# A change to a kernel

A Trainium2 kernel in raw Bass for eight cores. Each change is traced through the code before it is run; then its result is given, and at the end why.

## The inputs

The reference program's inputs, by name, type and shape, before any split over the cores:

~~~text
L0_attn_x: float32 [2, 4096, 2048]
L0_attn_w_dq: float32 [2048, 128]
L0_attn_gamma_q: float32 [128]
L0_attn_w_uq: float32 [128, 2048]
L0_attn_w_dkv: float32 [2048, 192]
L0_attn_gamma_kv: float32 [128]
L0_attn_w_ukv: float32 [128, 1280]
L0_attn_w_o: float32 [4096, 2048]
L0_ffn_w_up: float32 [4096, 2048]
L0_ffn_w_down: float32 [2048, 4096]
~~~

## The kernel

This version passes the check below. Parts that the changes do not touch are left out, as marked.

~~~python
import contextlib
import numpy as np
import ml_dtypes
import concourse.bass as bass
import concourse.mybir as mybir
from concourse.bass_utils import run_bass_kernel_spmd
F32 = mybir.dt.float32
BF16 = mybir.dt.bfloat16
I32 = mybir.dt.int32
AF = mybir.ActivationFunctionType
ALU = mybir.AluOpType
AX = mybir.AxisListType
BFD = ml_dtypes.bfloat16
B, S, D = 2, 4096, 2048
H, NKV = 16, 4
# ... lines 16 to 19 left out
EPS = 1e-5
CSC = float(1.0 / np.sqrt(128.0))
P = 128
NCH = 8
OWN = 8
IFF = 2 * D
NPC = 64
class Counts:
    def __init__(self, at=None):
        self.known = at
        self.at = {}
        self.n = {}
    def up(self, sem, *name, by=1):
        self.n[sem] = self.n.get(sem, 0) + by
        if name:
            self.at[(sem,) + name] = self.n[sem]
    def __call__(self, sem, *name):
        if self.known is None:
            return 1
        return self.known[(sem,) + name]
    def now(self, sem):
        return self.n.get(sem, 0)
# ... lines 42 to 47 left out
def attention_pairs():
    pairs = []
    for i in range(OWN):
        for g in range(NKV):
# ... lines 52 to 54 left out
            for kt in range(0, 4 * i, 2):
                runs.append(([(kt, 0, 0, 512), (kt + 1, 0, 512, 512)], False))
            for r, (tiles, diag) in enumerate(runs):
                pairs.append(Pair(n, tiles, diag, r == 0, r == len(runs) - 1))
# ... lines 59 to 62 left out
SUM_AT = {}
for _k in range(48):
    _at = 20 + 16 * _k // 3
    while _at in SUM_AT or PAIRS[_at].diag:
        _at += 1
    SUM_AT[_at] = _k
STREAM = [("x", k) for k in range(32)]
# ... lines 70 to 80 stand in the diff
    LAND[_it] = 16 * _uses[_s]
RING_END = {s: [it for it in STREAM[:N5] if SLOT[it] == s][-1] for s in (3, 4)}
def build_program():
    first = Counts()
    _write(first)
    second = Counts(first.at)
    return _write(second)
def _write(c):
    nc = bass.Bass("TRN2", target_bir_lowering=False,
                   detect_race_conditions=False)
    def din(name, shape, dtype=F32):
        return nc.dram_tensor(name, list(shape), dtype,
                              kind="ExternalInput").ap()
    x_pc = din("x_pc", (32, P, D))
    x_own = din("x_own", (OWN * P, D))
# ... lines 96 to 101 left out
    w_pc = din("w_pc", (NPC, P, D))
# ... lines 103 to 106 left out
    ropeQ = din("ropeQ", (P, OWN * 64))
# ... lines 108 to 112 left out
    out_own = nc.dram_tensor("out_own", [OWN * P, D], F32,
                             kind="ExternalOutput").ap()
    x1_dram = nc.dram_tensor("x1_dram", [4 * P, D], F32,
                             kind="Internal").ap()
    top = contextlib.ExitStack()
    def sem(name):
        return top.enter_context(nc.semaphore(name))
    with top:
# ... lines 121 to 125 left out
        def at(name, cols, dtype, off, rows=P):
            return nc.alloc_sbuf_tensor_at(name, [rows, cols], dtype, offset=off)
        R_W = region(65536)
        R_Q = region(32768)
        R_Y = region(32768)
        R_R = region(24576)
        R_K = region(32768)
        R_I = region(16384)
        R_S = region(4096)
# ... lines 135 to 140 stand in the diff
        E = [at(f"e{i}", 1024, BF16, R_Y + 24576 + 2048 * i) for i in range(3)]
        wuvb = at("wuvb", 8 * CKV, BF16, R_Y + 24576 + 6144)
        o_ = R_W
        xT = [at(f"xT{i}", D, BF16, o_ + 4096 * i) for i in range(6)]
        wdkvb = at("wdkvb", 16 * 192, BF16, o_ + 24576)
        wdqb = at("wdqb", D, BF16, o_ + 30720)
        wuqb = at("wuqb", D, BF16, o_ + 34816)
        qtok = at("qtok", D, BF16, o_ + 38912)
        rkt = [at(f"rkt{i}", 512, F32, o_ + 43008 + 2048 * i) for i in range(2)]
        rqt = at("rqt", OWN * 64, F32, o_ + 47104)
# ... lines 151 to 166 left out
        ksq = at("ksq", D, BF16, R_I)
        qsq = at("qsq", D, BF16, R_I + 4096)
        wuqf = at("wuqf", D, F32, R_I + 8192)
        wuvf = at("wuvf", 8 * CKV, F32, R_S)
        Wp = [at(f"wp{h}", D, BF16, R_W + 4096 * h) for h in range(H)]
        wob = [at(f"wob{i}", D, BF16, R_I + 4096 * i) for i in range(4)]
        Ob = [at(f"ob{i}", 512, BF16, R_S + 1024 * i) for i in range(2)]
        dg = [at(f"dg{i}", 512, BF16, R_S + 2048 + 1024 * i) for i in range(2)]
        hb = [at(f"hb{q}", IFF, BF16, R_W + 8192 * q) for q in range(OWN)]
        y2 = [at(f"y2_{t}", D, F32, R_Y + 8192 * t) for t in range(4)]
        y2 += [at(f"y2_{t + 4}", D, F32, R_Q + 8192 * t) for t in range(4)]
        yt = [at(f"yt{i}", D, F32, R_K + 16384 + 8192 * i) for i in range(2)]
        y1 = y2[0:4] + [yt[t % 2] for t in range(4)]
        xqT = [at(f"xqT{t}", D, BF16, R_Q + 4096 * t) for t in range(OWN)]
        wq = [at(f"wq{i}", D, BF16, R_K + 4096 * i) for i in range(8)]
        ints = [at(f"ints{i}", D, I32, R_I + 8192 * i) for i in range(2)]
        rl = [at(f"rl{i}", 512, F32, R_S + 2048 * i) for i in range(2)]
        def small(name, cols, dtype=F32):
            nbytes = cols * (2 if dtype == BF16 else 4)
            return at(name, cols, dtype, region((nbytes + 31) // 32 * 32))
        iden = small("iden", P, BF16)
        onesb = small("onesb", P, BF16)
        onesf = small("onesf", P)
        maskb = small("maskb", 32, BF16)
        wsum = small("wsum", NPC)
        wt = small("wt", 4)
        bsA = small("bsA", 60)
        mvA = small("mvA", 20)
        km = small("km", 8)
        qm = small("qm", 8)
        kmx = small("kmx", 1)
        rt = small("rt", 8)
        ex = small("ex", 32)
# ... lines 200 to 206 stand in the diff
        mv1 = small("mv1", OWN * 2)
        bst = small("bst", OWN * 24)
        bst1 = bst
        assert end[0] <= nc.sbuf_usable_end, end[0] - nc.sbuf_usable_end
        ps = top.enter_context(nc.psum_tensor("ps", [P, 4096], F32))
        psb = ps.bitcast(BF16)
        def bank(b):
            return ps[:, b * 512:(b + 1) * 512]
        def bankb(b):
            return psb[:, b * 1024:(b + 1) * 1024]
# ... lines 217 to 223 stand in the diff
        out_stored = sem("out_stored")
        pe1, dve1, act1, pool1 = sem("pe_kv"), sem("dve_kv"), sem("act_kv"), sem("pool_kv")
        pe2, dve2, act2, pool2 = sem("pe_att"), sem("dve_att"), sem("act_att"), sem("pool_att")
        pe3, dve3, act3, pool3 = sem("pe_out"), sem("dve_out"), sem("act_out"), sem("pool_out")
        pe4_, dve4_, act4_, pool4_ = sem("ffn_pe"), sem("ffn_dve"), sem("ffn_act"), sem("ffn_pool")
        NCONST, NWTS = 12 * 16, 2 * 16
        def order(oc):
# ... lines 231 to 233 left out
            else:
                for half in range(2):
                    for q in range(OWN):
                        yield q, half
        T_AFTER_UP = {4: 0, 6: 1}
        T_AFTER_DOWN = {(0, 0): 2, (0, 1): 3, (2, 0): 4, (2, 1): 5, (4, 0): 6, (4, 1): 7}
        def consumed(e, item):
            kind, k = item
            if kind == "x":
                e.wait_ge(pool1, c("pool1", "x", k))
            elif kind == "wo":
                e.wait_ge(pool2, c("pool2", "wo", k))
            elif kind == "ws" and k < 48:
                e.wait_ge(dve2, c("dve2", "ws", k))
            elif kind == "ws":
                e.wait_ge(act3, c("act3", "ws", k))
            else:
                e.wait_ge(pool4_, c("pool", "wq", k))
        def landed(e, item):
            e.wait_ge(ring_landed[SLOT[item]], LAND[item])
        with nc.Block() as blk:
            @blk.sync
            def _(s):
                sources = {"x": x_pc, "wo": wo_pc, "ws": w_pc, "wf": w_pc}
                def piece(item):
                    if PRIOR[item]:
                        consumed(s, PRIOR[item])
                    s.dma_start(out=ring[SLOT[item]][:], in_=sources[item[0]][item[1]]
                                ).then_inc(ring_landed[SLOT[item]], 16)
                def residual(t):
                    s.dma_start(out=y1[t][:], in_=x_own[t * P:(t + 1) * P, :]).then_inc(xres_landed[t], 16)
                for item in STREAM[:N5]:
                    piece(item)
                consumed(s, RING_END[3])
# ... lines 268 to 302 stand in the diff
                s.wait_ge(out_stored, 16 * OWN)
            @blk.gpsimd
            def _(p):
                p.dma_start(out=wdkvb[:], in_=wdkv_t).then_inc(wts, 16)
                p.dma_start(out=wdqb[:], in_=wdq_t).then_inc(wts, 16)
                for n in range(32):
                    landed(p, ("x", n))
                    if n >= 4:
                        p.wait_ge(pe1, c("pe1", "x", n - 4))
                    src = ring[SLOT[("x", n)]]
# ... lines 313 to 320 left out
                for n in range(32):
# ... lines 322 to 324 left out
                    elif n == 0:
                        p.wait_ge(pe1, c("pe1", "qn", NCH - 1))
                    p.tensor_copy(wob[n % 4][:], ring[SLOT[("wo", n)]][:]).then_inc(pool2, 1)
                    c.up("pool2", "wo", n)
                def clip(n):
                    if n >= 8:
                        p.wait_ge(pe4_, c("pe", "w", n - 8))
                    elif n == 4:
                        p.wait_ge(dve3, c("dve3", "xint", 7))
                        p.wait_ge(spilled[2], 16)
                        p.wait_ge(spilled[3], 16)
                    p.wait_ge(dve4_, c("dve", "wint", n))
                    p.tensor_scalar(wq[n % 8][:], ringi[SLOT[("wf", n)]][:], 1.0, -1.0,
                                    op0=ALU.min, op1=ALU.max).then_inc(pool4_, 1)
                    c.up("pool", "wq", n)
                for t in range(OWN):
                    p.wait_ge(dve3, c("dve3", "xint", t))
                    p.wait_ge(pe3, c("pe3", "out", t, 3))
# ... lines 343 to 365 stand in the diff
                def main(r, k):
                    at0 = (r % 2) * 1024
                    if r == 0 and k == 0:
                        e.wait_ge(wts, NWTS)
                    if r >= 2 and k == 0:
                        e.wait_ge(dve1, c("dve1", "z", r - 2))
                    n = 4 * r + k
# ... lines 373 to 386 left out
                def turn(r):
# ... lines 388 to 393 left out
                    for j in range(4):
                        e.transpose(bankb(4)[:, j * P:(j + 1) * P], zt[:, (4 * r + j) * P:(4 * r + j + 1) * P], iden[:])
                        e.transpose(psb[64:128, 4 * 1024 + 512 + j * P:4 * 1024 + 512 + (j + 1) * P],
                                    krb[:, j * 64:(j + 1) * 64], iden[:])
                    e.transpose(bankb(7)[:, 0:P], cqb[:], iden[:]).then_inc(pe1, 1)
                    c.up("pe1", "T", r)
                def knope(r):
# ... lines 401 to 403 left out
                    e.matmul(bank(5), wukb[:, 0:128], zT[:], start=True, stop=True)
                    e.matmul(bank(6), wukb[:, 128:256], zT[:], start=True, stop=True).then_inc(pe1, 1)
                    c.up("pe1", "kn", r)
                def uq(r):
                    e.wait_ge(dve1, c("dve1", "cqT", r))
                    e.matmul(bank(7), cqT[:], wuqb[:, 1536:2048], start=True, stop=True)
                    e.wait_ge(act1, c("act1", "kn", r))
                    e.wait_ge(dve1, c("dve1", "kr", r))
                    for k in range(3):
                        i = e.matmul(bank(4 + k), cqT[:], wuqb[:, k * 512:(k + 1) * 512], start=True, stop=True)
                    i.then_inc(pe1, 1)
                    c.up("pe1", "uq", r)
                def knorm(r):
                    e.wait_ge(dve1, c("dve1", "qrope", r))
                    e.wait_ge(act1, c("act1", "ksq", r))
                    for g in range(NKV):
                        i = e.matmul(bank(7), selb[:, 3 - g:131 - g], ksq[:, g * 512:(g + 1) * 512], start=g == 0, stop=g == 3)
                    i.then_inc(pe1, 1)
                    c.up("pe1", "kn2", r)
                def qturn(r):
                    e.wait_ge(act1, c("act1", "uq", r, 2))
                    for h in range(H):
                        i = e.transpose(bankb(5 + h // 8)[:, h % 8 * P:(h % 8 + 1) * P], qtok[:, h * P:(h + 1) * P], iden[:])
                    i.then_inc(pe1, 1)
                    c.up("pe1", "qT", r)
                def qnorm(r):
                    e.wait_ge(act1, c("act1", "qsq", r))
                    for g in range(NKV):
                        i = e.matmul(bank(5), selb[:, 3 - g:131 - g], qsq[:, g * 512:(g + 1) * 512], start=g == 0, stop=g == 3)
# ... lines 433 to 451 left out
                e.matmul(bank(4)[:, 0:32], onesf[0:4, :], ex[0:4, :], start=True, stop=True).then_inc(pe1, 1)
# ... lines 453 to 493 left out
                def sums(n):
# ... lines 495 to 497 left out
                    for b in range(4):
                        i = e.matmul(bank(7)[:, b:b + 1], Ob[n % 2][0:1, b * P:(b + 1) * P], onesb[0:1, 0:1],
# ... lines 500 to 502 left out
                def spread(n):
                    e.wait_ge(dve2, c("dve2", "dg", n))
                    e.matmul(bank(7), onesb[:], dg[n % 2][:], start=True, stop=True).then_inc(pe2, 1)
# ... lines 506 to 526 left out
                def out(t, k):
                    if t:
                        e.wait_ge(dve3, c("dve3", "y", t - 1, k))
                    elif k == 0:
# ... lines 531 to 533 left out
                    for h in range(H):
                        i = e.matmul(bank(k), Q4[t][:, h * P:(h + 1) * P], Wp[h][:, k * 512:(k + 1) * 512],
# ... lines 536 to 538 left out
                def xturn(t):
                    e.wait_ge(pool3, c("pool3", "xq", t))
                    if t:
                        e.wait_ge(dve3, c("dve3", "xT", t - 1))
                        e.wait_ge(act3, c("act3", "xT", t - 1))
                    else:
                        e.wait_ge(dve3, c("dve3", "su"))
                    for half in range(2):
                        for b in range(8):
                            dc = half * 8 + b
                            i = e.transpose(bankb(6 + half)[:, b * P:(b + 1) * P], xqT[t][:, dc * P:(dc + 1) * P], iden[:])
                        i.then_inc(pe3, 1)
                        c.up("pe3", "xT", t, half)
                for t in range(OWN):
                    for k in range(4):
                        out(t, k)
                        if t == 0 and k == 0:
                            e.wait_ge(dve3, c("dve3", "wtu"))
                            e.matmul(bank(7)[:, 0:2], onesf[:], wt[:, 0:2], start=True, stop=True).then_inc(pe3, 1)
                            c.up("pe3", "su")
                        if k == 0 and t >= 2:
                            xturn(t - 2)
# ... lines 561 to 572 stand in the diff
                            e.wait_ge(act4_, c("act", "hT", q - 1, 3))
                        for b in range(8):
                            k = r * 8 + b
                            i = e.transpose(bankb(bnk)[:, b * P:(b + 1) * P], hb[q][:, k * P:(k + 1) * P], iden[:])
                        i.then_inc(pe4_, 1)
                        c.up("pe", "hT", q, r)
                def matmuls(q, act_of, chunk, start, stop, last, *name):
                    for k in range(16):
                        n = chunk * 4 + k // 4
                        if k % 4 == 0:
                            e.wait_ge(pool4_, c("pool", "wq", n))
                        i = e.matmul(bank(q), act_of(k), wq[n % 8][:, k % 4 * 512:(k % 4 + 1) * 512],
                                     start=start and k == 0, stop=stop and k == 15)
                        if last and k % 4 == 3 and k < 15:
                            i.then_inc(pe4_, 1)
                            c.up("pe", "w", n)
                    i.then_inc(pe4_, 1)
                    c.up("pe", *name)
                    if last:
# ... lines 592 to 598 stand in the diff
                        if q < 4:
                            e.wait_ge(dve3, c("dve3", "y", 7, q))
                        elif q == 6:
                            e.wait_ge(dve3, c("dve3", "xT", 7))
# ... lines 603 to 618 stand in the diff
                        if ic == 7 and q in T_AFTER_UP:
                            hturn(T_AFTER_UP[q])
                for oc in range(4):
                    for q, half in order(oc):
                        if half == 0 and oc:
                            e.wait_ge(dve4_, c("dve", "y", oc - 1, q))
                        elif half == 0:
                            e.wait_ge(act4_, c("act", "hT", q, 3))
                            e.wait_ge(dve4_, c("dve", "hT", q, 2))
                        matmuls(q, lambda k: hb[q][:, (half * 16 + k) * P:(half * 16 + k + 1) * P],
                                8 + oc * 2 + half, half == 0, half == 1, q == 7, "down", oc, q, half)
                        if oc == 0 and (q, half) in T_AFTER_DOWN:
                            hturn(T_AFTER_DOWN[(q, half)])
            @blk.vector
            def _(v):
# ... lines 634 to 636 left out
                def own1():
                    v.wait_ge(dve1, c.now("dve1"))
                v.wait_ge(consts, NCONST)
                done1(v.tensor_scalar(wukb[:], wukf[:], gkc[:], None, op0=ALU.mult))
                done1(v.tensor_scalar(wuqb[:], wuqf[:], gqc[:], None, op0=ALU.mult))
                w3 = ap3(wuvf, 0, [[1024, P], [P, 8], [1, P]])
                done1(v.tensor_tensor(w3, w3, ap3(gbc, 0, [[P, P], [0, 8], [1, P]]), op=ALU.mult))
# ... lines 644 to 646 left out
                done1(v.tensor_tensor(ap3(wuvb, 0, [[1024, P], [P, 8], [1, P]]), w3,
                                      ap3(gw0, 0, [[8, P], [1, 8], [0, P]]), op=ALU.subtract), "weights")
                def norm(r):
# ... lines 650 to 661 left out
                    done1(v.tensor_scalar(var, var, float(EPS), None, op0=ALU.add), "var", r)
                    rk = rkt[r % 2]
                    v.wait_ge(rk_landed[r % 2], 16 * (r // 2 + 1))
                    done1(v.tensor_tensor(ap3(kt1, 0, [[256, P], [128, 2], [64, 2], [1, 64]]),
                                          ap3(ps, at0 + P, [[4096, P], [512, 2], [192, 2], [1, 64]]),
                                          ap3(rk, 0, [[512, P], [128, 2], [64, 2], [1, 64]]), op=ALU.mult))
                    for odd in range(2):
                        done1(v.tensor_tensor(ap3(kt2, odd, [[256, P], [128, 2], [64, 2], [2, 32]]),
                                              ap3(ps, at0 + P + 1 - odd, [[4096, P], [512, 2], [192, 2], [2, 32]]),
                                              ap3(rk, 256 + odd, [[512, P], [128, 2], [64, 2], [2, 32]]), op=ALU.mult))
# ... lines 672 to 674 left out
                    done1(v.tensor_tensor(krb[:], kt1[:], kt2[:], op=ALU.add), "krope", r)
                    v.wait_ge(act1, c("act1", "rstd", r))
                    for k, o_ in enumerate(spots):
                        dst = zt[:, (4 * r + k) * P:(4 * r + k + 1) * P] if k < 4 else cqb[:]
                        done1(v.tensor_scalar(dst, ps[:, o_:o_ + P], mvA[:, 2 * k:2 * k + 1], mvA[:, 2 * k + 1:2 * k + 2],
                                              op0=ALU.subtract, op1=ALU.mult), *(("z", r) if k == 4 else ()))
# ... lines 681 to 749 left out
                def weigh(n):
# ... lines 751 to 754 left out
                    done2(v.reciprocal(r_, bank(7)[:, 0:4]))
                    v.wait_ge(dve2, c.now("dve2"))
                    if n >= 2:
                        v.wait_ge(pe2, c("pe2", "bc", n - 2))
                    done2(v.tensor_tensor(ap3(dg[n % 2], 0, [[512, P], [P, 4], [1, P]]),
                                          ap3(iden, 0, [[P, P], [0, 4], [1, P]]),
                                          ap3(rec, n % 2 * 4, [[8, P], [1, 4], [0, P]]), op=ALU.mult), "dg", n)
                def normed(n):
                    v.wait_ge(pe2, c("pe2", "bc", n))
                    v.wait_ge(dve2, c("dve2", "o", n))
                    done2(v.tensor_tensor(Q4[n // 4][:, n % 4 * 512:(n % 4 + 1) * 512], Ob[n % 2][:], bank(7), op=ALU.mult),
                          "ot", n)
                def wunit(u):
                    v.wait_ge(pe2, c("pe2", "wunit", u))
                    done2(v.tensor_copy(Wp[u // 4][:, u % 4 * 512:(u % 4 + 1) * 512], bank(6)), "wp", u)
                def wsums(k):
                    item = ("ws", k)
                    landed(v, item)
                    done2(v.tensor_reduce(wsum[:, k:k + 1], ring[SLOT[item]][:], axis=AX.X, op=ALU.add,
                                          apply_absolute_value=True), "ws", k)
# ... lines 775 to 790 left out
                def done3(ins, *name):
                    ins.then_inc(dve3, 1)
                    c.up("dve3", *name)
                def own3():
                    v.wait_ge(dve3, c.now("dve3"))
                def done(ins, *name):
                    ins.then_inc(dve4_, 1)
                    c.up("dve", *name)
                def scale(out, k, dn, own):
                    dn(v.tensor_scalar(sc[:, k:k + 1], out, float(EPS), None, op0=ALU.max))
                    own()
                    dn(v.reciprocal(sc[:, 16 + k:17 + k], sc[:, k:k + 1]))
                    own()
                def wint(n):
                    landed(v, ("wf", n))
                    s_ = SLOT[("wf", n)]
                    done(v.tensor_scalar(ringi[s_][:], ring[s_][:], (rsupv if n < 32 else rsdnv)[:], None, op0=ALU.mult),
                         "wint", n)
                def wmean(which, s, rs, dn, own, *name):
                    dn(v.tensor_scalar(s[:], bank(7)[:, 0:1], 1.0 / float(IFF * D), float(EPS), op0=ALU.mult, op1=ALU.max))
                    own()
                    dn(v.reciprocal(rs[:], s[:]), *name)
                    own()
                def xcopy(t):
                    v.wait_ge(pe3, c("pe3", "xT", t, 0))
# ... lines 816 to 821 stand in the diff
                    for k in range(4):
                        cols = y1[t][:, k * 512:(k + 1) * 512]
                        v.wait_ge(pe3, c("pe3", "out", t, k))
                        v.wait_ge(xres_landed[t], 16)
                        done3(v.tensor_tensor(cols, bank(k), cols, op=ALU.add), "y", t, k)
                        own3()
                        done3(v.bn_stats(bst1[:, t * 24 + k * 6:t * 24 + k * 6 + 6], cols))
                        if t == 0 and k == 1:
                            v.wait_ge(pe3, c("pe3", "su"))
                            wmean("su", supv, rsupv, done3, own3, "su")
                        if k == 1 and t >= 2:
                            xcopy(t - 2)
                    own3()
                    m_, r_ = mv1[:, 2 * t:2 * t + 1], mv1[:, 2 * t + 1:2 * t + 2]
                    done3(v.bn_aggr(mv1[:, 2 * t:2 * t + 2], bst1[:, t * 24:t * 24 + 24]))
                    own3()
                    done3(v.tensor_scalar(r_, r_, float(EPS), None, op0=ALU.add), "var", t)
                    v.wait_ge(act3, c("act3", "rstd", t))
                    done3(v.tensor_scalar(y1[t][:], y1[t][:], m_, r_, op0=ALU.subtract, op1=ALU.mult), "x1", t)
                    own3()
                    done3(v.tensor_reduce(sc[:, 32 + t:33 + t], y1[t][:], axis=AX.X, op=ALU.max, apply_absolute_value=True))
                    own3()
                    scale(sc[:, 32 + t:33 + t], t, done3, own3)
                    if t >= 2:
# ... lines 846 to 886 stand in the diff
                        v.wait_ge(res_landed[q - 4], 16)
                    cols = y2[q][:, oc * 512:(oc + 1) * 512]
# ... lines 889 to 915 stand in the diff
                            down(oc, q)
                        for n in wint_after.get((oc, q), ()):
                            wint(n)
                        if oc == 3:
                            own()
                            done(v.bn_aggr(mv[:, q * 2:q * 2 + 2], bst[:, q * 24:q * 24 + 24]))
                            own()
                            done(v.tensor_scalar(mv[:, q * 2 + 1:q * 2 + 2], mv[:, q * 2 + 1:q * 2 + 2], float(EPS), None,
                                                 op0=ALU.add), "mv", q)
                            v.wait_ge(act4_, c("act", "rstd", q))
                            own()
                            done(v.tensor_scalar(y2[q][:], y2[q][:], mv[:, q * 2:q * 2 + 1], mv[:, q * 2 + 1:q * 2 + 2],
                                                 op0=ALU.subtract, op1=ALU.mult), "out", q)
            @blk.scalar
            def _(a):
# ... lines 931 to 942 left out
                def rstd(r):
# ... lines 944 to 946 left out
                    a.wait_ge(act1, c.now("act1"))
                    done1(a.activation(var, var, AF.Exp, scale=-0.5), "rstd", r)
                def qcopy(r):
                    a.wait_ge(pe1, c("pe1", "qT", r))
                    done1(a.activation(Q4[r][:, 1024:2048], bankb(6), AF.Copy))
                    a.wait_ge(act1, c.now("act1"))
# ... lines 953 to 956 left out
                def keys(r):
                    a.wait_ge(pe1, c("pe1", "kn", r))
                    for odd in range(2):
                        done1(a.activation(ap3(Kf, r * D + odd * 512, [[NCH * D, 64], [1024, 2], [1, 512]]),
                                           ap3(ps, 5 * 512, [[4096, 64], [512, 2], [1, 512]], 64 * odd), AF.Copy),
                              *(("kn", r) if odd else ()))
                    a.wait_ge(act1, c.now("act1"))
# ... lines 964 to 967 left out
                def queries(r):
# ... lines 969 to 971 left out
                    for k in range(3):
                        done1(a.activation(ap3(qtok, 32 * k, [[D, P], [P, H], [1, 32]]),
                                           ap3(ps, (4 + k) * 512, [[4096, P], [32, H], [1, 32]]), AF.Copy), "uq", r, k)
# ... lines 975 to 988 left out
                a.wait_ge(act1, c.now("act1"))
                done1(a.activation(rt[0:4, :], rt[0:4, :], AF.Exp, scale=0.5), "root")
                a.wait_ge(dve1, c("dve1", "negB"))
                for k, p_ in enumerate(PAIRS):
# ... lines 993 to 996 left out
                    a.activation(E[k % 3][:, 0:p_.width], ps[:, at0:at0 + p_.width], AF.Exp, scale=CSC,
                                 bias=negB[:, p_.n:p_.n + 1]).then_inc(act2, 1)
                    c.up("act2", "exp", k)
                def done3(ins, *name):
                    ins.then_inc(act3, 1)
                    c.up("act3", *name)
                def wsums(k):
                    item = ("ws", k)
                    landed(a, item)
                    done3(a.activation(ring[SLOT[item]][:], ring[SLOT[item]][:], AF.Abs, accum_out=wsum[:, k:k + 1]), "ws", k)
# ... lines 1007 to 1013 stand in the diff
                    if t >= 2:
                        xcopy(t - 2)
                    r_ = mv1[:, 2 * t + 1:2 * t + 2]
                    a.wait_ge(dve3, c("dve3", "var", t))
                    done3(a.activation(r_, r_, AF.Ln))
                    a.wait_ge(act3, c.now("act3"))
                    done3(a.activation(r_, r_, AF.Exp, scale=-0.5), "rstd", t)
                    for k in rest.get(t, ()):
                        wsums(k)
                    if t >= 4:
                        a.wait_ge(dve3, c("dve3", "x1", t))
                        a.dma_start(out=x1_dram[(t - 4) * P:(t - 3) * P, :], in_=y1[t][:]).then_inc(spilled[t - 4], 16)
                xcopy(6)
                xcopy(7)
                def done(ins, *name):
                    ins.then_inc(act4_, 1)
                    c.up("act", *name)
                def relu(ic, q):
                    k = ic * OWN + q
# ... lines 1033 to 1052 stand in the diff
                    done(a.activation(var, var, AF.Ln))
                    a.wait_ge(act4_, c.now("act"))
                    done(a.activation(var, var, AF.Exp, scale=-0.5), "rstd", q)
    return nc
def _own_rows(cc):
    return (512 * np.arange(OWN)[:, None] + 4 * np.arange(P)[None, :] + cc).reshape(-1)
def _host_inputs(inputs, core):
# ... lines 1060 to 1066 left out
    up = np.asarray(inputs["L0_ffn_w_up"], np.float32)
# ... lines 1068 to 1075 left out
    own = _own_rows(cc)
    cols = np.concatenate([96 * np.arange(H)[:, None] + 32 * k + np.arange(32)[None, :] for k in range(3)]
# ... lines 1078 to 1094 left out
    tq = np.stack([Cq[own], Sq[own]]).reshape(2, OWN, P, QR).transpose(2, 1, 0, 3).reshape(P, OWN * 64)
# ... lines 1096 to 1099 left out
    return {
        "x_pc": x_pc,
        "x_own": np.ascontiguousarray(xs[own]),
        "wdq_t": np.ascontiguousarray(w_dq.reshape(16, P, CQ).transpose(1, 0, 2).reshape(P, 16 * CQ)),
        "wdkv_t": np.ascontiguousarray(w_dkv.reshape(16, P, CKV + KR).transpose(1, 0, 2).reshape(P, 16 * (CKV + KR))),
        "wuq_p": np.ascontiguousarray(w_uq[:, cols]),
# ... lines 1106 to 1129 left out
~~~

## The check

Each version is built for the chip and then run in the instruction-level simulator with its race detector on. The run must end, and the outputs must be finite and agree with the reference within bounds. A version can fail by a data race, a semaphore race, a deadlock, NaN or inf, wrong values, a read of memory that it has not written, or a refusal by the build. The simulator fills memory that was never written with NaN and refuses most reads of bytes that still belong to an earlier tile.

## Change 1, to the kernel above

~~~diff
--- before.py
+++ after.py
@@ -70,11 +70,22 @@
 for k in range(16):
     STREAM += [("wo", 2 * k), ("ws", 3 * k), ("wo", 2 * k + 1), ("ws", 3 * k + 1), ("ws", 3 * k + 2)]
 N5 = len(STREAM)
-STREAM += [("ws", k) for k in range(48, 64)] + [("wf", k) for k in range(NPC)]
+for k in range(48, 64):
+    STREAM.append(("ws", k))
+    if k in (53, 56, 59, 62):
+        STREAM.append(("wf", (k - 53) // 3))
+STREAM += [("wf", k) for k in range(4, NPC)]
+N3 = STREAM.index(("wf", 7))
 SLOT, LAND, PRIOR = {}, {}, {}
-_uses, _user = [0] * 5, [None] * 5
+_uses, _user = [0] * 7, [None] * 7
+_last3 = [(p - N5) % 3 for p in range(N3 - 3, N3)]
 for _p, _it in enumerate(STREAM):
-    _s = _p % 5 if _p < N5 else (_p - N5) % 3
+    if _p < N5:
+        _s = _p % 5
+    elif _p < N3:
+        _s = (_p - N5) % 3
+    else:
+        _s = ([5, 6] + _last3)[(_p - N3) % 5]
     SLOT[_it], PRIOR[_it] = _s, _user[_s]
     _uses[_s] += 1
     _user[_s] = _it
@@ -135,6 +146,7 @@
         Q4 = [at(f"q4_{i}", D, BF16, R_Q + 4096 * i) for i in range(OWN)]
         ring = [at(f"ring{i}", D, F32, R_R + 8192 * i) for i in range(3)]
         ring += [at(f"ring{i + 3}", D, F32, R_Y + 8192 * i) for i in range(2)]
+        ring += [at(f"ring{i + 5}", D, F32, R_I + 8192 * i) for i in range(2)]
         ringi = [r.bitcast(I32) for r in ring]
         Kf = at("kf", NCH * D, BF16, R_K)
         zt = at("zt", S, BF16, R_Y + 16384)
@@ -200,7 +212,8 @@
         negB = small("negB", 32)
         rec = small("rec", 8)
         supv, rsupv, sdnv, rsdnv = small("supv", 1), small("rsupv", 1), small("sdnv", 1), small("rsdnv", 1)
-        srow1, srow2 = small("srow1", OWN), small("srow2", OWN)
+        sq1, sq127, srow2 = small("sq1", OWN), small("sq127", OWN), small("srow2", OWN)
+        up128, dn128 = small("up128", 1), small("dn128", 1)
         hm = small("hm", OWN * 8)
         sc = small("sc", 48)
         mv = small("mv", OWN * 2)
@@ -217,7 +230,7 @@
         consts = sem("consts_landed")
         wts = sem("weights_landed")
         rk_landed = [sem(f"rk_landed{i}") for i in range(2)]
-        ring_landed = [sem(f"ring_landed{i}") for i in range(5)]
+        ring_landed = [sem(f"ring_landed{i}") for i in range(7)]
         xres_landed = [sem(f"xres_landed{t}") for t in range(OWN)]
         spilled = [sem(f"x1_spilled{t}") for t in range(4)]
         res_landed = [sem(f"res_landed{t}") for t in range(4)]
@@ -268,35 +281,22 @@
                 consumed(s, RING_END[4])
                 residual(0)
                 residual(1)
-                for k in (48, 49):
-                    piece(("ws", k))
+                for item in STREAM[N5:N5 + 2]:
+                    piece(item)
                 s.wait_ge(pe2, c("pe2", "pv", len(PAIRS) - 1))
                 s.wait_ge(pe2, c("pe2", "wunit", 63))
                 residual(2)
                 residual(3)
-                for k in range(50, 54):
-                    piece(("ws", k))
+                for item in STREAM[N5 + 2:N5 + 6]:
+                    piece(item)
                 residual(4)
                 residual(5)
-                for k in range(54, 64):
-                    piece(("ws", k))
-                piece(("wf", 0))
-                piece(("wf", 1))
-                s.wait_ge(dve3, c("dve3", "xint", 4))
-                s.wait_ge(spilled[0], 16)
-                residual(6)
-                piece(("wf", 2))
-                s.wait_ge(dve3, c("dve3", "xint", 5))
-                s.wait_ge(spilled[1], 16)
-                residual(7)
-                for k in range(3, 39):
-                    piece(("wf", k))
-                s.wait_ge(pe4_, c("pe", "up", 7, 7))
-                for t in range(4):
-                    s.wait_ge(spilled[t], 16)
-                    s.dma_start(out=y2[4 + t][:], in_=x1_dram[t * P:(t + 1) * P, :]).then_inc(res_landed[t], 16)
-                for k in range(39, NPC):
-                    piece(("wf", k))
+                for item in STREAM[N5 + 6:]:
+                    if item == ("wf", 7):
+                        s.wait_ge(pool3, c("pool3", "xq", 6))
+                    elif item == ("wf", 8):
+                        s.wait_ge(pool3, c("pool3", "xq", 7))
+                    piece(item)
                 for t in range(OWN):
                     s.wait_ge(dve4_, c("dve", "out", t))
                     s.dma_start(out=out_own[t * P:(t + 1) * P, :], in_=y2[t][:]).then_inc(out_stored, 16)
@@ -343,23 +343,13 @@
                     p.tensor_scalar(xqT[t][:], ints[t % 2][:], 127.0, -127.0,
                                     op0=ALU.min, op1=ALU.max).then_inc(pool3, 1)
                     c.up("pool3", "xq", t)
-                    for n in {5: (0, 1), 6: (2,), 7: (3,)}.get(t, ()):
+                    for n in {2: (0,), 3: (1,), 4: (2,), 5: (3,)}.get(t, ()):
                         clip(n)
-                for n in range(4, 32):
-                    clip(n)
-                def hround(q):
-                    for half in range(2):
-                        p.wait_ge(dve4_, c("dve", "hint", q, half))
-                        p.tensor_scalar(hb[q][:, half * D:(half + 1) * D], ints[half][:], 127.0, -127.0,
-                                        op0=ALU.min, op1=ALU.max).then_inc(pool4_, 1)
-                        c.up("pool", "h", q, half)
-                for n in range(32, 35):
-                    clip(n)
-                for q in range(OWN):
-                    hround(q)
-                    for n in {0: (35,), 4: (36, 37, 38, 39)}.get(q, ()):
-                        clip(n)
-                for n in range(40, NPC):
+                    if t in (4, 5):
+                        p.wait_ge(spilled[t - 4], 16)
+                        p.dma_start(out=y1[t + 2][:], in_=x_own[(t + 2) * P:(t + 3) * P, :]
+                                    ).then_inc(xres_landed[t + 2], 16)
+                for n in range(4, NPC):
                     clip(n)
             @blk.tensor
             def _(e):
@@ -561,12 +551,15 @@
                 def hturn(q):
                     for r in range(4):
                         bnk = (q + r % 2) % 8
-                        e.wait_ge(pool4_, c("pool", "h", q, r // 2))
+                        if r < 2:
+                            e.wait_ge(dve4_, c("dve", "hround", q))
+                        else:
+                            e.wait_ge(act4_, c("act", "hround", q))
                         if r >= 2:
                             e.wait_ge(*((act4_, c("act", "hT", q, r - 2)) if r % 2 else (dve4_, c("dve", "hT", q, r - 2))))
                         elif r == 1:
                             if q < 7:
-                                e.wait_ge(act4_, c("act", "relu", 7, q + 1))
+                                e.wait_ge(dve4_, c("dve", "h", 7, q + 1))
                             else:
                                 e.wait_ge(dve4_, c("dve", "y", 0, 0))
                         elif q:
@@ -592,7 +585,7 @@
                         c.at[("pe", "w", n)] = c.now("pe")
                 def up(ic, q):
                     if ic:
-                        e.wait_ge(act4_, c("act", "relu", ic - 1, q))
+                        e.wait_ge(dve4_, c("dve", "h", ic - 1, q))
                     else:
                         e.wait_ge(dve3, c("dve3", "xT", q))
                         e.wait_ge(act3, c("act3", "xT", q))
@@ -603,16 +596,17 @@
                         elif q == 7:
                             e.wait_ge(dve4_, c("dve", "sd"))
                     matmuls(q, lambda k: xqT[q][:, k * P:(k + 1) * P], ic, True, True, q == 7, "up", ic, q)
-                xturn(6)
                 for q in range(OWN):
-                    if q == 4:
+                    up(0, q)
+                    if q == 0:
+                        xturn(6)
+                    if q == 3:
                         xturn(7)
-                    if q == 6:
+                    if q == 5:
                         e.wait_ge(dve3, c("dve3", "wtd"))
                         e.wait_ge(act3, c("act3", "xT", 7))
                         e.matmul(bank(7)[:, 0:2], onesf[:], wt[:, 2:4], start=True, stop=True).then_inc(pe4_, 1)
                         c.up("pe", "sd")
-                    up(0, q)
                 for ic in range(1, 8):
                     for q in range(OWN):
                         up(ic, q)
@@ -816,6 +810,8 @@
                     done3(v.tensor_copy(xqT[t][:, 0:1024], bankb(6)), "xT", t)
                 v.wait_ge(dve2, c.now("dve2"))
                 done3(v.memset(wt[:], 0.0))
+                done3(v.memset(up128[:], 128.0))
+                done3(v.memset(dn128[:], -128.0))
                 own3()
                 done3(v.tensor_reduce(wt[:, 0:1], wsum[:, 0:32], axis=AX.X, op=ALU.add), "wtu")
                 for t in range(OWN):
@@ -846,41 +842,45 @@
                         v.wait_ge(pool3, c("pool3", "xq", t - 2))
                     done3(v.tensor_scalar(ints[t % 2][:], y1[t][:], sc[:, 16 + t:17 + t], 127.0, op0=ALU.mult, op1=ALU.mult),
                           "xint", t)
-                    done3(v.tensor_scalar(srow1[:, t:t + 1], sc[:, t:t + 1], supv[:], 1.0 / 127.0, op0=ALU.mult, op1=ALU.mult),
-                          "xrow", t)
-                    for n in {5: (0, 1), 6: (2,), 7: (3,)}.get(t, ()):
+                    done3(v.tensor_scalar(sq1[:, t:t + 1], sc[:, t:t + 1], supv[:], 1.0 / 127.0, op0=ALU.mult, op1=ALU.mult))
+                    for n in {2: (0,), 3: (1,), 4: (2,), 5: (3,)}.get(t, ()):
                         wint(n)
-                xcopy(6)
+                own3()
+                done3(v.tensor_tensor(sq1[:], sq1[:], sq1[:], op=ALU.mult))
+                own3()
+                done3(v.tensor_scalar(sq127[:], sq1[:], 127.0, None, op0=ALU.mult))
                 v.wait_ge(act3, c("act3", "ws", 63))
                 done3(v.tensor_reduce(wt[:, 2:3], wsum[:, 32:64], axis=AX.X, op=ALU.add), "wtd")
-                xcopy(7)
-                v.wait_ge(pe4_, c("pe", "sd"))
-                wmean("sd", sdnv, rsdnv, done, lambda: v.wait_ge(dve4_, c.now("dve")), "sd")
+                own3()
                 def own():
                     v.wait_ge(dve4_, c.now("dve"))
                 def square(ic, q):
                     k = ic * OWN + q
                     v.wait_ge(act4_, c("act", "relu", ic, q))
                     cols = hb[q][:, ic * 512:(ic + 1) * 512]
-                    done(v.tensor_tensor(cols, rl[k % 2][:], rl[k % 2][:], op=ALU.mult), "h", ic, q)
+                    done(v.tensor_tensor(cols, bank(q), rl[k % 2][:], op=ALU.mult), "h", ic, q)
                     own()
                     done(v.tensor_reduce(hm[:, q * 8 + ic:q * 8 + ic + 1], cols, axis=AX.X, op=ALU.max))
                 def hround(q):
                     own()
                     done(v.tensor_reduce(sc[:, 40 + q:41 + q], hm[:, q * 8:q * 8 + 8], axis=AX.X, op=ALU.max))
                     own()
-                    scale(sc[:, 40 + q:41 + q], 8 + q, done, own)
+                    done(v.tensor_scalar(sc[:, 8 + q:9 + q], sc[:, 40 + q:41 + q], sq1[:, q:q + 1], float(EPS),
+                                         op0=ALU.mult, op1=ALU.max))
+                    own()
+                    done(v.reciprocal(sc[:, 24 + q:25 + q], sc[:, 8 + q:9 + q]))
+                    own()
+                    done(v.tensor_scalar(sc[:, 24 + q:25 + q], sc[:, 24 + q:25 + q], sq127[:, q:q + 1], None, op0=ALU.mult),
+                         "hscale", q)
                     done(v.tensor_scalar(srow2[:, q:q + 1], sc[:, 8 + q:9 + q], sdnv[:], 1.0 / 127.0, op0=ALU.mult, op1=ALU.mult))
                     own()
-                    for half in range(2):
-                        if q:
-                            v.wait_ge(pool4_, c("pool", "h", q - 1, half))
-                        done(v.tensor_scalar(ints[half][:], hb[q][:, half * D:(half + 1) * D], sc[:, 24 + q:25 + q], 127.0,
-                                             op0=ALU.mult, op1=ALU.mult), "hint", q, half)
+                    done(v.tensor_scalar(hb[q][:, 0:D], hb[q][:, 0:D], sc[:, 24 + q:25 + q], 128.0, op0=ALU.mult, op1=ALU.add),
+                         "hround", q)
                 def hcopy(q):
                     for r in (0, 2):
                         v.wait_ge(pe4_, c("pe", "hT", q, r))
-                        done(v.tensor_copy(hb[q][:, r * 1024:(r + 1) * 1024], bankb(q)), "hT", q, r)
+                        done(v.tensor_scalar(hb[q][:, r * 1024:(r + 1) * 1024], bankb(q), 128.0, None, op0=ALU.subtract),
+                             "hT", q, r)
                 def down(oc, q):
                     v.wait_ge(pe4_, c("pe", "down", oc, q, 1))
                     if oc == 0 and q >= 4:
@@ -889,27 +889,36 @@
                     done(v.scalar_tensor_tensor(cols, bank(q), srow2[:, q:q + 1], cols, op0=ALU.mult, op1=ALU.add), "y", oc, q)
                     own()
                     done(v.bn_stats(bst[:, q * 24 + oc * 6:q * 24 + oc * 6 + 6], cols))
+                wint_at = {(0, 0): (4, 5), (0, 1): (6,), (0, 2): (7,), (7, 2): (36, 37), (7, 4): (38, 39)}
+                for ic in range(1, 7):
+                    for k in range(4):
+                        wint_at[ic, 2 * k] = (4 * (ic + 1) + k,)
+                for k in range(4):
+                    wint_at[6, 2 * k + 1] = (32 + k,)
                 for ic in range(8):
                     for q in range(OWN):
-                        if ic == 7:
-                            for n in {0: (32, 33, 34), 1: (35,)}.get(q, ()):
-                                wint(n)
-                        elif q % 2 == 0:
-                            wint(4 * (ic + 1) + q // 2)
+                        for n in wint_at.get((ic, q), ()):
+                            wint(n)
                         square(ic, q)
-                        if ic == 7:
+                        if ic == 0 and q == 1:
+                            xcopy(6)
+                        elif ic == 0 and q == 3:
+                            xcopy(7)
+                        elif ic == 0 and q == 6:
+                            v.wait_ge(pe4_, c("pe", "sd"))
+                            wmean("sd", sdnv, rsdnv, done, own, "sd")
+                        elif ic == 7:
                             hround(q)
                             if q >= 2:
                                 hcopy(q - 2)
-                            for n in {3: (36, 37), 4: (38, 39)}.get(q, ()):
-                                wint(n)
                 down(0, 0)
                 hcopy(6)
                 down(0, 1)
                 hcopy(7)
-                wint_after = {(0, 5): (40, 41), (0, 6): (42, 43), (0, 7): (44, 45, 46, 47, 48, 49, 50),
-                              (1, 1): (51,), (1, 2): (52,), (1, 3): (53,), (1, 4): (54,), (1, 7): (55, 56, 57, 58),
-                              (2, 0): (59,), (2, 1): (60,), (2, 2): (61,), (2, 3): (62,), (2, 7): (63,)}
+                wint_after = {(0, 2): (40,), (0, 3): (41,), (0, 4): (42,), (0, 5): (43,), (0, 6): (44,),
+                              (0, 7): (45, 46, 47, 48, 49, 50, 51, 52),
+                              (1, 1): (53,), (1, 2): (54,), (1, 3): (55,), (1, 4): (56,), (1, 7): (57, 58, 59, 60),
+                              (2, 1): (61,), (2, 2): (62,), (2, 3): (63,)}
                 for oc in range(4):
                     for q in range(OWN):
                         if oc or q >= 2:
@@ -1007,7 +1016,7 @@
                 def xcopy(t):
                     a.wait_ge(pe3, c("pe3", "xT", t, 1))
                     done3(a.activation(xqT[t][:, 1024:2048], bankb(7), AF.Copy), "xT", t)
-                rest = {-1: (48, 49), 0: (50, 51, 52), 1: (53, 54, 55), 2: (56, 57, 58), 3: (59, 60, 61), 4: (62, 63)}
+                rest = {-1: (48, 49), 0: (50, 51, 52), 1: (53, 54), 2: (55,), 3: (56, 57), 4: (58, 59), 5: (60, 61, 62), 6: (63,)}
                 for k in rest[-1]:
                     wsums(k)
                 for t in range(OWN):
@@ -1033,20 +1042,34 @@
                     a.wait_ge(pe4_, c("pe", "up", ic, q))
                     if k >= 2:
                         a.wait_ge(dve4_, c("dve", "h", (k - 2) // OWN, (k - 2) % OWN))
-                    if k < OWN:
-                        a.wait_ge(dve3, c("dve3", "xrow", q))
-                    done(a.activation(rl[k % 2][:], bank(q), AF.Relu, scale=srow1[:, q:q + 1]), "relu", ic, q)
+                    done(a.activation(rl[k % 2][:], bank(q), AF.Relu), "relu", ic, q)
+                def hround(q):
+                    a.wait_ge(dve4_, c("dve", "hscale", q))
+                    done(a.activation(hb[q][:, D:IFF], hb[q][:, D:IFF], AF.Relu, scale=sc[:, 24 + q:25 + q], bias=up128[:]),
+                         "hround", q)
                 def hcopy(q):
                     for r in (1, 3):
                         a.wait_ge(pe4_, c("pe", "hT", q, r))
-                        done(a.activation(hb[q][:, r * 1024:(r + 1) * 1024], bankb((q + 1) % 8), AF.Copy), "hT", q, r)
-                for ic in range(8):
+                        done(a.activation(hb[q][:, r * 1024:(r + 1) * 1024], bankb((q + 1) % 8), AF.Relu, bias=dn128[:]),
+                             "hT", q, r)
+                def reload(t):
+                    a.wait_ge(pe4_, c("pe", "up", 7, 2 * t + 1))
+                    a.wait_ge(spilled[t], 16)
+                    a.dma_start(out=y2[4 + t][:], in_=x1_dram[t * P:(t + 1) * P, :]).then_inc(res_landed[t], 16)
+                for ic in range(7):
                     for q in range(OWN):
                         relu(ic, q)
-                        if ic == 7 and q in T_AFTER_UP:
-                            hcopy(T_AFTER_UP[q])
-                for q in range(2, 8):
-                    hcopy(q)
+                relu(7, 0)
+                for q in range(OWN):
+                    if q < 7:
+                        relu(7, q + 1)
+                    hround(q)
+                    if q >= 2:
+                        hcopy(q - 2)
+                        if q < 6:
+                            reload(q - 2)
+                hcopy(6)
+                hcopy(7)
                 for q in range(OWN):
                     var = mv[:, q * 2 + 1:q * 2 + 2]
                     a.wait_ge(dve4_, c("dve", "mv", q))
~~~

### Trace

1. Hunks in order.
- Stream: "wf" 0 to 3 are interleaved among "ws" 53 to 63. There are seven slots, and slots 5 and 6 start at `N3`, the index of ("wf", 7).
- Tiles: `ring[5]` and `ring[6]` lie at R_I and R_I + 8192, the bytes of `ints[0]` and `ints[1]`. `srow1` becomes `sq1` and `sq127`; `up128` and `dn128` are new.
- Semaphores: `ring_landed` grows to 7.
- Sync: residuals 6 and 7 and the x1 reloads leave this queue. Waits on "xq" 6 and 7 now precede "wf" 7 and 8.
- Pool: `clip(0..3)` move to t = 2 to 5, residuals 6 and 7 come here, and `hround` goes.
- Tensor: `hturn` waits on the new "hround" names. `up` waits on "h" instead of "relu". `xturn(6)` moves after `up(0, 0)`, `xturn(7)` after `up(0, 3)`, and the "sd" matmul after `up(0, 5)`.
- Vector: memsets, `sq1` and `sq127`; `square` reads bank q; `hround` is in place; `xcopy(6)`, `xcopy(7)` and "sd" move inside the ic = 0 loop; the `wint` schedule changes.
- Scalar: `rest` is rescheduled, relu is unscaled, `hround` and `reload` are new.

2. Ring slots. `N5` is 32 + 80 = 112 and `N3` is N5 + 16 + 7 = N5 + 23. `_last3` is [20 % 3, 21 % 3, 22 % 3] = [2, 0, 1]. So wf7 takes slot 5, wf8 slot 6, wf9 slot 2, wf10 slot 0, wf11 slot 1 and wf12 slot 5. The item at N5 + 20 in slot 2 is wf4, so PRIOR of wf9 is wf4. wf7 and wf8 have PRIOR None and first LAND 16. The numbering agrees with itself.

3. Does wf7 overwrite `ints[0]` while Pool still reads it? Sync issues it after `s.wait_ge(pool3, c("pool3", "xq", 6))`. The last reader of `ints[0]` is "xq" at t = 6, and the old "hint" writes are removed. wf8 waits on "xq" 7 for `ints[1]` likewise. Ordered.

4. Can the interleaved stream stall at slot reuse? Offsets from N5: wf0 6, ws54 7, ws56 9, wf1 10, ws59 13, wf2 14, ws62 17, wf3 18, ws63 19, wf4 20.
- First: ws56 needs wf0 clipped (Pool t = 2, after Vector's `wint(0)` at t = 2). Scalar wants ws56 at its t = 3.
- Middle: ws59 needs `clip(1)` at t = 3, and Scalar wants it at t = 4. ws62 needs `clip(2)` at t = 4 and is wanted at t = 5.
- Last: wf3 needs ws60, which Scalar consumes at t = 5 after `rstd`. The "var" for that precedes Vector's `wint(3)` at t = 5. wf6 needs ws63, consumed at Scalar's t = 6.
Each dependency points backwards, so the stream moves.

5. Pool's residuals. At t = 4 Pool has waited on "xint" 4 and then `spilled[0]`, the same two conditions that stood on Sync before `residual(6)`. `y1[6]` is `yt[0]`, used before by `y1[4]`. The spill comes from Scalar at the end of its t = 4, whose ws59 needs only `clip(1)`. At t = 5 the pattern repeats for `y1[7]`. `clip(0)` now writes `wq[0]`, over Kf, at t = 2, after `pe3` "out" 2, 3. That is behind all attention matmuls on TensorE, whose matmuls the Trainium skill states complete in program order.

6. The moved transposes. Tensor now runs `up(0, 0)`, `xturn(6)`, `up(0, 1)`, `up(0, 2)`, `up(0, 3)`, `xturn(7)`, and so on. After its wait on `pool3` "xq" t, `xturn(t)` for t > 0 has:
`e.wait_ge(dve3, c("dve3", "xT", t - 1))`
`e.wait_ge(act3, c("act3", "xT", t - 1))`
For `xturn(6)` these are xT 5 on both engines, done at t = 7 of their loops. For `xturn(7)` they are xT 6, so Vector's `xcopy(6)` and Scalar's `xcopy(6)` must both have run.

7. Where does Vector run `xcopy(6)`? Both old calls before the loops are removed. The new call is
`square(ic, q)` / `if ic == 0 and q == 1:` / `xcopy(6)`.
So it stands after `square(0, 0)` and `square(0, 1)`. Each square first executes `v.wait_ge(act4_, c("act", "relu", ic, q))`, so Vector must see relu(0, 0) and relu(0, 1) first.

8. Where does Scalar run relu(0, 0)? The printed unchanged lines between the two Scalar hunks are, after the t loop:
`xcopy(6)`
`xcopy(7)`
`def done(ins, *name):` and then `def relu(ic, q):`.
The hunks cover old lines 1007 to 1013 and from 1033 on; these two calls lie between, so they stay. They sit at the level of the `for t` loop. Scalar therefore completes both copies before any relu. Its `xcopy(7)` waits on `pe3` "xT" 7, 1, the second half of Tensor's `xturn(7)`.

9. Running the queues.
- Tensor: out(7, 3), `up(0, 0)` (needs "y" 7, 0 and wq 0 to 3, all available), `xturn(6)`, `up(0, 1..3)`, then `xturn(7)` stops at dve3 "xT" 6.
- Scalar: `xcopy(6)` finishes after `xturn(6)`. `xcopy(7)` stops at pe3 "xT" 7, 1.
- Vector: "wtd" is done, `wint(4)` and `wint(5)` can run, and `square(0, 0)` stops at act4_ "relu" 0, 0.
Tensor waits on Vector's `xcopy(6)`, Vector waits on Scalar's relu(0, 0), and Scalar waits on Tensor's `xturn(7)`.

10. Could another increment satisfy one of the three waits? `dve3` is raised only by Vector through `done3`. After "wtd" its only remaining uses are xT 6 and xT 7, so the count stays one below the waited value. `act4_` is raised first by relu(0, 0). `pe3` "xT" 7, 1 is the final `pe3` increment in the order, and `up` raises `pe4_`. Sync and Pool raise none of these. The cycle does not depend on timing.

11. Remaining places, briefly.
- `square` reads one PSUM and one SBUF tensor, which is legal, and follows relu on the same bank. `up(ic, q)` then waits on "h", ordering it after both reads.
- `up128` and `dn128` are set by memset before the first tile, and Scalar's later waits cover them.
- `reload(t)` waits on "up" 7, 2t + 1 before overwriting `xqT[2t]` and `xqT[2t + 1]`, and on `spilled[t]`.
- bf16 values between 128 and 255 step by 1, so adding 128 rounds to integers as intended.
These are all beyond the point where the run stops.

12. Weighing. The stream, the shared R_I bytes and the residual moves are ordered. The three-engine cycle around `xturn(7)` is certain on every schedule and is met before the first square, with no race found ahead of it. The forecast is a deadlock: Tensor at `xturn(7)`, Scalar at `xcopy(7)`, Vector at `square(0, 0)`.

Verdict before the run: it deadlocks (chance of passing: 3 in 100).

### Result

The version deadlocked.

~~~text
DeadlockException: Deadlock detected!
simulate(): machine quiescent with 5 timeline(s) still parked — deadlock:
  Core 0: DVE waits for ACT, ACT waits for PE, PE waits for DVE.
  Core 0: DVE is stuck at I-9942 (EventSemaphore, just before kernel.py:861): ffn_act (Sem142) is 0 and must be >= 1. ACT I-11787 (Activation, kernel.py:1045) would add 1, but comes 3 instructions after I-11784, where ACT is stuck; 103 more instructions would add to it.
  Core 0: ACT is stuck at I-11784 (EventSemaphore, just before kernel.py:1018): pe_out (Sem136) is 47 and must be >= 49. PE I-5484 (Matmult, kernel.py:539) would add 1, but comes 9 instructions after I-5475, where PE is stuck; 1 more instruction would add to it.
  Core 0: PE is stuck at I-5475 (EventSemaphore, just before kernel.py:539): dve_out (Sem137) is 143 and must be >= 144. DVE I-9953 (TensorCopy, kernel.py:810) would add 1, but comes 11 instructions after I-9942, where DVE is stuck; 1 more instruction would add to it.
  Core 0: PL is stuck at I-866 (EventSemaphore, just before kernel.py:337): ffn_dve (Sem141) is 6 and must be >= 9. DVE I-9943 (TensorTensor, kernel.py:861) would add 1, but comes 1 instruction after I-9942, where DVE is stuck; 339 more instructions would add to it.
  Core 0: SP is stuck at I-477 (EventSemaphore, just before kernel.py:274): ffn_pool (Sem143) is 6 and must be >= 7. PL I-867 (TensorScalarPtr, kernel.py:337) would add 1, but comes 1 instruction after I-866, where PL is stuck; 57 more instructions would add to it.
~~~

## Trying a fix

Step 9 found this cycle: DVE waits for ffn_act 1, ACT at pe_out 47 for 49, PE at dve_out 143 for 144. Scalar must release relu(0, 0) and relu(0, 1) before its two copies; moving them into its ic = 0 loop keeps the intended overlap.

~~~diff
--- before.py
+++ after.py
@@ -1033,6 +1033,4 @@
                         a.wait_ge(dve3, c("dve3", "x1", t))
                         a.dma_start(out=x1_dram[(t - 4) * P:(t - 3) * P, :], in_=y1[t][:]).then_inc(spilled[t - 4], 16)
-                xcopy(6)
-                xcopy(7)
                 def done(ins, *name):
                     ins.then_inc(act4_, 1)
@@ -1060,4 +1058,8 @@
                     for q in range(OWN):
                         relu(ic, q)
+                        if ic == 0 and q == 1:
+                            xcopy(6)
+                        elif ic == 0 and q == 3:
+                            xcopy(7)
                 relu(7, 0)
                 for q in range(OWN):
~~~

relu(0, 0) and relu(0, 1) need only `up(0, 0)`, `xturn(6)` and `up(0, 1)`. Both copies of tile 6 then release `xturn(7)`, and those of tile 7 release the "sd" matmul and `up(0, 6)`. The `act3` increments keep their order. The risk lies in what the deadlock hid: the in-place rounding, its transposes, the reloads and the new `wint` order. Their printed waits point backwards, so a pass is likely. Chance of passing: 84 in 100.

The patched version passed the check.

The run confirms that the ring of waits is gone and the check passes; it was not run on a chip. The patch cures the fault and keeps the change's overlap. "Scalar must release relu(0, 0) and relu(0, 1) before its two copies" is false for tile 6: `xcopy(6)` waits only for `xturn(6)`, and had finished. Moving `xcopy(7)` is what opens the ring. Putting Scalar's `xcopy(6)` behind relu(0, 1) adds a needless wait for `up(0, 1)`.

## Why change 1 failed

The deciding rule comes from the code and the message: each queue runs in order, and an increment queued behind a wait cannot satisfy it. In the passing kernel Vector called both copies before any `square`, so Scalar's early calls were safe. The Trainium skill lists an unsatisfiable set of semaphore waits among the causes of a hang, so a chip would hang too (not run).

The trace in hindsight. The forecast before the first run was right, and by the true cause. Steps 7 to 9 decided it.

Step 1 is false where it says that `xturn(7)` and the "sd" matmul move: the old loop issued them just before `up(0, 4)` and `up(0, 6)`, the new one issues them just after `up(0, 3)` and `up(0, 5)`, which is the same order. Only `xturn(6)` changes place on Tensor.

Step 11 is false in "These are all beyond the point where the run stops": the memsets of `up128` and `dn128` precede the first tile, so they run before the stop; only their uses lie beyond it.

The deadlock left open the claims of step 11 about values and reads from the first `square` on, since that run never got there; the patched version keeps those lines and passed the check. The deciding steps used printed lines only.

To carry over. When a change moves one engine's half of a two-engine PSUM evacuation past a new wait, find the other engine's queue. If what the moved half now waits for stands there behind a wait that itself needs the moved half, here through the next tile's transposes, none of the engines can go on. Standing behind a wait that does not need the moved half, such as that of Scalar's `xcopy(6)`, is harmless.
